# A change to a kernel

A Trainium2 kernel in Tile. Each change is traced through the code before it is run; then its result is given, and at the end why.

## The reference

~~~python
import numpy as np
import jax
import jax.numpy as jnp
def _softmax(x, axis=-1):
    return jax.nn.softmax(x, axis=axis)
def _gelu(x):
    return jax.nn.gelu(x, approximate=True)
def _silu(x):
    return jax.nn.silu(x)
def _sigmoid(x):
    return jax.nn.sigmoid(x)
def _layernorm(x, axis=-1, eps=1e-05):
    m = jnp.mean(x, axis=axis, keepdims=True)
    v = jnp.var(x, axis=axis, keepdims=True)
    return (x - m) / jnp.sqrt(v + eps)
def _scatter_add(tgt, idx, src, axis=0):
    return tgt.at[idx].add(src)
def _segment_sum(src, seg, n):
    return jax.ops.segment_sum(src, seg, n)
kernel_name = 'mk_seq_postln_d1_jaxref_r8_3449e5'
def setup_inputs(seed: int=0):
    np.random.seed(seed)
    _w = jnp.asarray
    def _L0_attn_setup():
        import jax, jax.numpy as jnp
        import numpy as np
        import math
        N_EMBD = 256
        N_HEAD = 16
        RATIO_KV = 4
        N_HEAD_KV = N_HEAD // RATIO_KV
        HEAD_DIM = N_EMBD // N_HEAD
        def alibi_slopes(n_heads):
            def pow2_slopes(n):
                start = 2 ** (-2 ** (-(math.log2(n) - 3)))
                return [start * start ** i for i in range(n)]
            if math.log2(n_heads).is_integer():
                return jnp.array(pow2_slopes(n_heads), dtype=jnp.float32)
            cp2 = 2 ** math.floor(math.log2(n_heads))
            base = pow2_slopes(cp2)
            if n_heads <= 2 * cp2:
                s = base + base[0::2]
            else:
                s = base + base[0::2] + base[1::2]
            return jnp.array(s[:n_heads], dtype=jnp.float32)
        key = jax.random.key(seed)
        ks = jax.random.split(key, 5)
        B, T = (4, 256)
        scale = 1.0 / math.sqrt(N_EMBD)
        x = jax.random.normal(ks[0], (B, T, N_EMBD), dtype=jnp.float32)
        Wq = jax.random.normal(ks[1], (N_EMBD, N_EMBD), dtype=jnp.float32) * scale
        Wk = jax.random.normal(ks[2], (N_EMBD, N_HEAD_KV * HEAD_DIM), dtype=jnp.float32) * scale
        Wv = jax.random.normal(ks[3], (N_EMBD, N_HEAD_KV * HEAD_DIM), dtype=jnp.float32) * scale
        Wo = jax.random.normal(ks[4], (N_EMBD, N_EMBD), dtype=jnp.float32) * scale
        return {'x': x, 'Wq': Wq, 'Wk': Wk, 'Wv': Wv, 'Wo': Wo}
    _L0_attn_in = _L0_attn_setup()
    def _L0_ffn_setup():
        import jax, jax.numpy as jnp
        import numpy as np
        E, H, I = (8, 256, 512)
        TOP_K = 1
        B, S = (1, 256)
        key = jax.random.key(seed)
        ks = jax.random.split(key, 7)
        std = 0.02
        return {'hidden_states': jax.random.normal(ks[0], (B, S, H), dtype=jnp.float32), 'router_w': jax.random.normal(ks[1], (E, H), dtype=jnp.float32) * std, 'gate_up_proj': jax.random.normal(ks[2], (E, H, 2 * I), dtype=jnp.float32) * std, 'down_proj': jax.random.normal(ks[3], (E, I, H), dtype=jnp.float32) * std, 'shared_gate_w': jax.random.normal(ks[4], (H, I), dtype=jnp.float32) * std, 'shared_up_w': jax.random.normal(ks[5], (H, I), dtype=jnp.float32) * std, 'shared_down_w': jax.random.normal(ks[6], (I, H), dtype=jnp.float32) * std}
    _L0_ffn_in = _L0_ffn_setup()
    _d = {'L0_attn_x': _L0_attn_in['x'], 'L0_attn_Wq': _L0_attn_in['Wq'], 'L0_attn_Wk': _L0_attn_in['Wk'], 'L0_attn_Wv': _L0_attn_in['Wv'], 'L0_attn_Wo': _L0_attn_in['Wo'], 'L0_ffn_router_w': _L0_ffn_in['router_w'], 'L0_ffn_gate_up_proj': _L0_ffn_in['gate_up_proj'], 'L0_ffn_down_proj': _L0_ffn_in['down_proj'], 'L0_ffn_shared_gate_w': _L0_ffn_in['shared_gate_w'], 'L0_ffn_shared_up_w': _L0_ffn_in['shared_up_w'], 'L0_ffn_shared_down_w': _L0_ffn_in['shared_down_w']}
    _x0 = _d['L0_attn_x']
    _d['L0_attn_x'] = jax.random.normal(jax.random.fold_in(jax.random.key(seed), 1), (2, 1024, 256), dtype=_x0.dtype)
    del _x0
    return _d
def reference(L0_attn_x, L0_attn_Wq, L0_attn_Wk, L0_attn_Wv, L0_attn_Wo, L0_ffn_router_w, L0_ffn_gate_up_proj, L0_ffn_down_proj, L0_ffn_shared_gate_w, L0_ffn_shared_up_w, L0_ffn_shared_down_w):
    def _L0_attn_ref(x, Wq, Wk, Wv, Wo):
        import jax, jax.numpy as jnp
        import numpy as np
        import math
        N_EMBD = 256
        N_HEAD = 16
        RATIO_KV = 4
        N_HEAD_KV = N_HEAD // RATIO_KV
        HEAD_DIM = N_EMBD // N_HEAD
        def alibi_slopes(n_heads):
            def pow2_slopes(n):
                start = 2 ** (-2 ** (-(math.log2(n) - 3)))
                return [start * start ** i for i in range(n)]
            if math.log2(n_heads).is_integer():
                return jnp.array(pow2_slopes(n_heads), dtype=jnp.float32)
            cp2 = 2 ** math.floor(math.log2(n_heads))
            base = pow2_slopes(cp2)
            if n_heads <= 2 * cp2:
                s = base + base[0::2]
            else:
                s = base + base[0::2] + base[1::2]
            return jnp.array(s[:n_heads], dtype=jnp.float32)
        B, T, C = x.shape
        rep = N_HEAD // N_HEAD_KV
        q = (x @ Wq).reshape(B, T, N_HEAD, HEAD_DIM).transpose(0, 2, 1, 3)
        k = (x @ Wk).reshape(B, T, N_HEAD_KV, HEAD_DIM).transpose(0, 2, 1, 3)
        v = (x @ Wv).reshape(B, T, N_HEAD_KV, HEAD_DIM).transpose(0, 2, 1, 3)
        k = jnp.repeat(k, rep, axis=1)
        v = jnp.repeat(v, rep, axis=1)
        scale = 1.0 / math.sqrt(HEAD_DIM)
        att = jnp.einsum('bhqd,bhkd->bhqk', q, k) * scale
        slopes = alibi_slopes(N_HEAD)
        pos = jnp.arange(T)
        rel = pos[None, :] - pos[:, None]
        alibi = slopes[:, None, None] * rel[None, :, :].astype(jnp.float32)
        alibi = jnp.repeat(alibi, rep, axis=0)[:N_HEAD]
        att = att + alibi[None]
        causal = jnp.triu(jnp.full((T, T), -jnp.inf, dtype=jnp.float32), k=1)
        att = att + causal[None, None]
        att = jax.nn.softmax(att.astype(jnp.float32), axis=-1).astype(q.dtype)
        y = jnp.einsum('bhqk,bhkd->bhqd', att, v)
        y = y.transpose(0, 2, 1, 3).reshape(B, T, C)
        return y @ Wo
    def _L0_ffn_ref(hidden_states, router_w, gate_up_proj, down_proj, shared_gate_w, shared_up_w, shared_down_w):
        import jax, jax.numpy as jnp
        import numpy as np
        E, H, I = (8, 256, 512)
        TOP_K = 1
        B, S = (1, 256)
        orig_shape = hidden_states.shape
        x = hidden_states.reshape(-1, H)
        T = x.shape[0]
        logits = x @ router_w.T
        top_vals, top_idx = jax.lax.top_k(logits, TOP_K)
        scores = jnp.full_like(logits, -jnp.inf)
        scores = scores.at[jnp.arange(T)[:, None], top_idx].set(top_vals)
        scores = jax.nn.sigmoid(scores.astype(jnp.float32)).astype(logits.dtype)
        xr = x[None, :, :] * scores.T[:, :, None]
        gate_up = jnp.einsum('eth,ehf->etf', xr, gate_up_proj)
        gate, up = jnp.split(gate_up, 2, axis=-1)
        routed = jnp.einsum('etf,efh->eth', up * jax.nn.silu(gate), down_proj)
        routed_sum = routed.sum(axis=0)
        shared = jax.nn.silu(x @ shared_gate_w) * (x @ shared_up_w) @ shared_down_w
        return (shared + routed_sum).reshape(orig_shape)
    x = L0_attn_x
    x = _layernorm(x + _L0_attn_ref(x, L0_attn_Wq, L0_attn_Wk, L0_attn_Wv, L0_attn_Wo), axis=-1)
    x = _layernorm(x + _L0_ffn_ref(x, L0_ffn_router_w, L0_ffn_gate_up_proj, L0_ffn_down_proj, L0_ffn_shared_gate_w, L0_ffn_shared_up_w, L0_ffn_shared_down_w), axis=-1)
    return x
_drawn_inputs = setup_inputs
def setup_inputs(seed=0):
    import zlib
    import numpy as np
    out = dict(_drawn_inputs(seed))
    spreads = {}
    factors = {'L0_ffn_router_w': 6.582,
     'L0_ffn_gate_up_proj': 6.186,
     'L0_ffn_down_proj': 6.175,
     'L0_ffn_shared_gate_w': 8.0,
     'L0_ffn_shared_up_w': 8.0,
     'L0_ffn_shared_down_w': 8.0}
    for name, (base, spread) in spreads.items():
        noise = np.random.default_rng([zlib.crc32(name.encode()), seed]).standard_normal(out[name].shape)
        drawn = base * np.exp(spread * noise) if base else spread * noise
        out[name] = jnp.asarray(drawn.astype(out[name].dtype))
    for name, factor in factors.items():
        out[name] = (out[name] * factor).astype(out[name].dtype)
    return out
~~~

## The kernel

This version passes the check below. Parts that the changes do not touch are left out, as marked.

~~~python
from contextlib import ExitStack
import concourse.bass as bass
import concourse.tile as tile
from concourse import mybir
from concourse.bass import ts
from concourse.masks import make_identity
from concourse._compat import with_exitstack
F32 = mybir.dt.float32
I32 = mybir.dt.int32
AF = mybir.ActivationFunctionType
ALU = mybir.AluOpType
AX = mybir.AxisListType
PSUM = bass.MemoryType.PSUM
P = 128
N_HEAD = 16
N_KV = 4
REP = N_HEAD // N_KV
HD = 16
PAD = 32
ROW_POS = 0
ROW_MAX = 1
ROW_HEAD = 16
EPS = 1e-5
MASKED = -3.0e38
LEAD = 10
MANUAL = {
# ... lines 27 to 31 left out
def alibi_slopes():
    start = 2.0 ** (-(2.0 ** (-(4 - 3))))
    return [start * start**i for i in range(N_KV)]
# ... lines 35 to 50 left out
):
    nc = tc.nc
    B, T, C = x.shape
    E, _, F2 = gate_up.shape
    FF = F2 // 2
    KC = C // P
    FC = FF // P
    QT = T // P
    NTT = B * QT
    TB = 512
    TPB = TB // P
    HALF = N_KV // 2
    OWN = 2
    NO = NTT - OWN
    SOON = 4
    SLOTS = (E * OWN + NO) * P
    ROW = C + 4
    NUM, WT = C, C + 1
    GROUPS = [(0, QT), (QT + TPB, TPB), (QT, TPB)]
# ... lines 70 to 72 left out
    const = ctx.enter_context(tc.tile_pool(name="const", bufs=1))
    stat = ctx.enter_context(tc.tile_pool(name="stat", bufs=4))
    attn_scope = ExitStack()
    acon = attn_scope.enter_context(tc.tile_pool(name="acon", bufs=1))
    xs = const.tile([P, NTT, ROW], F32, tag="xs", name="xs")
    wq_raw = acon.tile([P, KC, C], F32, tag="wq_raw", name="wq_raw")
    wk_raw = acon.tile([P, KC, N_KV * HD], F32, tag="wk_raw", name="wk_raw")
    wv_sb = acon.tile([P, KC, N_KV * HD], F32, tag="wv", name="wv_sb")
    wo_sb = acon.tile([P, KC, C], F32, tag="wo", name="wo_sb")
    rw_raw = acon.tile([E, C], F32, tag="rw_raw", name="rw_raw")
# ... lines 83 to 90 left out
    sh_gu = const.tile([P, KC, F2], F32, tag="sh_gu", name="sh_gu")
    sh_d = const.tile([P, FC, C], F32, tag="sh_d", name="sh_d")
# ... lines 93 to 96 left out
    for i in range(2):
        m = acon.tile([P, REP, N_KV, PAD], F32, tag=f"mneg{i}", name=f"mneg{i}")
        nc.gpsimd.memset(m, 0.0)
        mnegs.append(m)
    ident = const.tile([P, P], F32, tag="ident", name="ident")
    make_identity(nc, ident)
    neg_half = const.tile([P, 1], F32, tag="neg_half", name="neg_half")
    nc.gpsimd.memset(neg_half, -0.5)
    wq_pad = acon.tile([P, KC, REP, N_KV, PAD], F32, tag="wq_pad", name="wq_pad")
    wk_pad = acon.tile([P, KC, N_KV, PAD], F32, tag="wk_pad", name="wk_pad")
    nc.vector.memset(wk_pad, 0.0)
    nc.vector.memset(wq_pad, 0.0)
    for c in range(KC):
        nc.vector.tensor_scalar_mul(
            wq_pad[:, c, :, :, ROW_HEAD : ROW_HEAD + HD],
            wq_raw[:, c, :].rearrange("p (g r d) -> p r g d", g=N_KV, d=HD),
            scale,
        )
# ... lines 115 to 118 left out
    rowsel = acon.tile([P, 2], F32, tag="rowsel", name="rowsel")
    qbias = acon.tile([P, 1], F32, tag="qbias", name="qbias")
    slopes = acon.tile([P, N_KV], F32, tag="slopes", name="slopes")
    nc.vector.tensor_reduce(rowsel[:, 0:1], ident[:, ROW_POS::PAD], AX.X, ALU.add)
    nc.vector.tensor_reduce(rowsel[:, 1:2], ident[:, ROW_MAX::PAD], AX.X, ALU.add)
    for g, slope in enumerate(alibi_slopes()):
        nc.vector.tensor_scalar_mul(
            slopes[:, g : g + 1], ident[:, g * PAD + ROW_POS : g * PAD + ROW_POS + 1], slope
        )
    nc.vector.tensor_reduce(qbias, slopes, AX.X, ALU.add)
    kaug = acon.tile([P, T], F32, tag="kaug", name="kaug")
    nc.gpsimd.iota(
        kaug, [[1, T]], base=0, channel_multiplier=0, allow_small_or_imprecise_dtypes=True
    )
    nc.vector.tensor_scalar(kaug, kaug, rowsel[:, 0:1], rowsel[:, 1:2], ALU.mult, ALU.add)
    vs = []
    for b in range(B):
        v = acon.tile([P, QT, N_KV, PAD], F32, tag=f"v{b}", name=f"v_{b}")
        nc.gpsimd.memset(v, 0.0)
        nc.gpsimd.memset(v[:, :, :, HD : HD + 1], 1.0)
        vs.append(v)
    iota_e = const.tile([P, E], F32, tag="iota_e", name="iota_e")
    nc.gpsimd.iota(
        iota_e, [[1, E]], base=0, channel_multiplier=0, allow_small_or_imprecise_dtypes=True
    )
    ones = const.tile([P, P], F32, tag="ones", name="ones")
    nc.gpsimd.memset(ones, 1.0)
    before = const.tile([P, P], F32, tag="before", name="before")
    nc.gpsimd.affine_select(
        out=before,
        in_=ones,
        pattern=[[1, P]],
        compare_op=ALU.is_gt,
        fill=0.0,
        base=0,
        channel_multiplier=-1,
    )
    hot = const.tile([P, NTT, E], F32, tag="hot", name="hot")
    top = const.tile([P, NTT], F32, tag="top", name="top")
    first_e = const.tile([P, NTT], F32, tag="first_e", name="first_e")
    rank_f = const.tile([P, NTT], F32, tag="rank_f", name="rank_f")
    slots = const.tile([P, NTT], I32, tag="slots", name="slots")
    slots2 = const.tile([P, NTT], I32, tag="slots2", name="slots2")
    cum = const.tile([P, NTT + 1, E], F32, tag="cum", name="cum")
    nc.gpsimd.memset(cum[:, 0], 0.0)
    more_e = const.tile([P, NO], I32, tag="more_e", name="more_e")
    how_many = const.tile([P, 1], I32, tag="how_many", name="how_many")
    x1T = const.tile([P, KC, NTT * P], F32, tag="x1T", name="x1T")
    rwT = acon.tile([P, KC, E], F32, tag="rwT", name="rwT")
    logits = const.tile([P, NTT, E], F32, tag="logits", name="logits")
    slot_x = tc.dram_tile([SLOTS, ROW], F32, name="slot_x")
    z_dram = tc.dram_tile([NTT * P, C], F32, name="z_dram")
    slot_xt = slot_x.rearrange("(n p) c -> p n c", p=P)
    nc.gpsimd.iota(
        xs[:, :, NUM : NUM + 1].bitcast(I32), [[P, NTT], [0, 1]], base=0, channel_multiplier=1
    )
    nc.gpsimd.memset(xs[:, :, WT + 1 :], 0.0)
    def layernorm(t):
        st = stat.tile([P, nc.vector.BN_STATS_DIM], F32, tag="bn", name="bn")
        mv = stat.tile([P, nc.vector.BN_AGGR_DIM], F32, tag="mv", name="mv")
        rstd = stat.tile([P, 1], F32, tag="rstd", name="rstd")
        nc.vector.bn_stats(st, t)
        nc.vector.bn_aggr(mv, st)
        nc.vector.tensor_scalar_add(rstd, mv[:, 1:2], EPS)
        nc.gpsimd.tensor_tensor(rstd, rstd, neg_half, ALU.pow)
        return lambda: nc.vector.tensor_scalar(
            t, t, mv[:, 0:1], rstd, ALU.subtract, ALU.mult
        )
    def scatter(to, rows, index, last, group):
        inst = nc.gpsimd.indirect_dma_start(
            out=to,
            out_offset=bass.IndirectOffsetOnAxis(ap=index, axis=0),
            in_=rows,
            in_offset=None,
            bounds_check=last,
            oob_is_err=False,
        )
        tc.declare_no_dep(inst.ins, group=group, reason="rows differ")
        tc.add_to_no_dep_group(group, inst.ins)
    def scatter_x(tt, index):
        scatter(slot_x, xs[:, tt, :], index, SLOTS - 1, "x")
    with (
        tc.tile_pool(name="xT", bufs=1) as xTp,
        tc.tile_pool(name="qk", bufs=2) as qkp,
        tc.tile_pool(name="probT", bufs=4) as ptp,
        tc.tile_pool(name="rowmax", bufs=2) as mp,
        tc.tile_pool(name="y", bufs=2) as yp,
        tc.tile_pool(name="rt", bufs=1) as rtp,
        tc.tile_pool(name="sh", bufs=1) as shp,
        tc.tile_pool(name="ps_st", bufs=3, space=PSUM) as ps_st,
        tc.tile_pool(name="ps_y", bufs=1, space=PSUM) as ps_y,
        tc.tile_pool(name="ps_m", bufs=1, space=PSUM) as ps_m,
        tc.manual_schedule(engines=MANUAL),
    ):
        qT, kT, xT = {}, {}, {}
        empty = shp.tile([P, ROW], F32, tag="th", name="empty")
        nc.gpsimd.memset(empty, 0.0)
        nc.gpsimd.memset(empty[:, NUM : NUM + 1].bitcast(I32), NTT * P)
        nc.sync.dma_start(out=slot_xt, in_=empty.unsqueeze(1).broadcast_to([P, SLOTS // P, ROW]))
        def pj_tile(name):
            return ps_m.tile([P, 512], F32, tag="m", name=name)
        def own_tiles(b, xTb):
            xT[b] = xTb
            kT[b] = qkp.tile([P, T], F32, tag="kT", name=f"kT_{b}")
            qT[b] = qkp.tile([P, REP, T], F32, tag="qT", name=f"qT_{b}")
        def project(dst, b, w, cols):
            for c in range(KC):
                nc.tensor.matmul(
                    dst, lhsT=w(c), rhs=xT[b][:, c, cols], start=(c == 0), stop=(c == KC - 1)
                )
        def wq_of(r):
            return lambda c: wq_pad[:, c, r].rearrange("p g d -> p (g d)")
        def wk_of(c):
            return wk_pad[:, c].rearrange("p g d -> p (g d)")
        def turn_x(b, i):
            if b not in xT:
                xTb = ptp.tile([P, KC, T], F32, tag="pT", name=f"xT_{b}")
                own_tiles(b, xTb)
            tp = ps_st.tile([P, KC, 512], F32, tag="st", name="xtp")
            for c in range(KC):
                for j in range(4):
                    nc.tensor.transpose(tp[:, c, ts(j, P)], xs[:, b * QT + i + j, ts(c, P)], ident)
            nc.scalar.copy(xT[b][:, :, i * P : (i + 4) * P], tp)
        def do_kv(b, i):
            cols = slice(i * P, (i + 4) * P)
            pj = ps_st.tile([P, 2, 512], F32, tag="st", name="kvpj")
            project(pj[:, 0], b, wk_of, cols)
            nc.vector.tensor_add(kT[b][:, cols], pj[:, 0], kaug[:, cols])
            pv = pj[:, 1, : 4 * N_KV * HD].rearrange("p (j g d) -> p j g d", j=4, d=HD)
            for j in range(4):
                for c in range(KC):
                    nc.tensor.matmul(
                        pv[:, j].rearrange("p g d -> p (g d)"),
                        lhsT=xT[b][:, c, ts(i + j, P)],
                        rhs=wv_sb[:, c, :],
                        start=(c == 0),
                        stop=(c == KC - 1),
                    )
            nc.scalar.copy(vs[b][:, i : i + 4, :, 0:HD], pv)
        def do_q(b, r, i):
            cols = slice(i * P, (i + 4) * P)
            pj = ps_st.tile([P, 2, 512], F32, tag="st", name="qpj")
            for j in range(2):
                project(pj[:, j], b, wq_of(r + j), cols)
                nc.scalar.activation(qT[b][:, r + j, cols], pj[:, j], AF.Identity, bias=qbias)
        def projections():
            halves = [(b, i) for b in range(B) for i in range(0, QT, 4)][1:]
            pieces = [(4, lambda h=halves[0]: turn_x(*h))]
            for h, after in zip(halves, [*halves[1:], None]):
                pieces.append((11, lambda h=h: do_kv(*h)))
                pieces.append((14, lambda h=h: do_q(h[0], 0, h[1])))
                if after:
                    pieces.append((4, lambda h=after: turn_x(*h)))
                pieces.append((14, lambda h=h: do_q(h[0], 2, h[1])))
            return pieces
        def first_projections():
            own_tiles(0, xTp.tile([P, KC, T], F32, tag="xT", name="xT_0"))
            cols = slice(0, 512)
            warm = ps_st.tile([P, 2, 512], F32, tag="st", name="warm")
            zeros = mnegs[0].rearrange("p r g d -> p (r g d)")
            for i in range(2):
                nc.tensor.matmul(warm[:, i], lhsT=zeros[:, :P], rhs=zeros, start=True, stop=True)
            tp = ps_st.tile([P, KC, 512], F32, tag="st", name="xtp0")
            for c in range(KC):
                for j in range(4):
                    nc.tensor.transpose(tp[:, c, ts(j, P)], xs[:, j, ts(c, P)], ident)
            nc.scalar.copy(xT[0][:, 0, cols], tp[:, 0])
            nc.vector.tensor_copy(xT[0][:, 1, cols], tp[:, 1])
            do_kv(0, 0)
            for r in range(0, REP, 2):
                do_q(0, r, 0)
        def s_units(b, qt):
            units = [(0, REP, qt, 1)]
            done = 0
            while done < qt:
                n = 4 if qt - done >= 4 else 2 if qt - done >= 2 else 1
                units += [(r, 4 // n, done, n) for r in range(0, REP, 4 // n)]
                done += n
            return [(b, qt, *u) for u in units]
        rowmax, parts = {}, {}
        def start_s(unit, h):
            b, qt, r0, nr, key, n = unit
            if (b, qt) not in rowmax:
                rowmax[b, qt] = (
                    mp.tile([P, N_KV, REP, P], F32, tag="diag", name="diag"),
                    mp.tile([P, N_KV, REP, 4], F32, tag="past", name="past", bufs=6),
# ... lines 305 to 307 left out
            sp = ps_st.tile([P, HALF, 512], F32, tag="st", name="s_ps")
            mms = []
            for r in range(nr):
                for j in range(HALF):
                    rows = slice((h * HALF + j) * PAD, (h * HALF + j + 1) * PAD)
                    mms.append(
                        lambda r=r, j=j, rows=rows: nc.tensor.matmul(
                            sp[:, j, r * n * P : (r + 1) * n * P],
                            lhsT=qT[b][rows, r0 + r, ts(qt, P)],
                            rhs=kT[b][rows, key * P : (key + n) * P],
                            start=True,
                            stop=True,
                        )
                    )
            return sp, mms
        def end_s(unit, h, sp, last):
            b, qt, r0, nr, key, n = unit
            diag, past = rowmax[b, qt]
            gs = slice(h * HALF, (h + 1) * HALF)
            if key != qt:
                nc.vector.tensor_reduce(
                    past[:, gs, r0 : r0 + nr, parts[b, qt][key]],
                    sp.rearrange("p j (r k) -> p j r k", r=nr),
                    AX.X,
                    ALU.max,
                    negate=True,
                )
                return
            nc.scalar.copy(diag[:, gs].rearrange("p g r k -> p g (r k)"), sp)
            if last:
                nc.gpsimd.affine_select(
                    out=diag,
                    in_=diag,
                    pattern=[[0, REP * N_KV], [-1, P]],
                    compare_op=ALU.is_ge,
                    fill=MASKED,
                    base=0,
                    channel_multiplier=1,
                )
                for k in range(2):
                    ks = slice(k * HALF, (k + 1) * HALF)
                    at(
                        slot + 2 + k,
                        lambda ks=ks: nc.vector.tensor_reduce(
                            past[:, ks, :, 0], diag[:, ks], AX.X, ALU.max, negate=True
                        ),
                    )
        qS = {}
        def join_maxima(b, qt):
            past = rowmax.pop((b, qt))[1]
            nc.vector.tensor_reduce(
                mnegs[qt % 2][:, :, :, ROW_MAX].rearrange("p r g -> p g r"),
                past[:, :, :, : len(parts[b, qt])],
                AX.X,
                ALU.min,
            )
        def spread_maxima(b, qt):
            mT = ps_m.tile([P, REP, P], F32, tag="m", name="mT")
            for r in range(REP):
                nc.tensor.transpose(
                    mT[:, r, :], mnegs[qt % 2][:, r].rearrange("p g d -> p (g d)"), ident
                )
            q = mp.tile([P, REP, P], F32, tag="qS", name="qS")
            nc.vector.tensor_add(q, qT[b][:, :, ts(qt, P)], mT)
            qS[b, qt] = q
        probs, yTs = {}, {}
        def start_t(b, qt, kt, h):
            tp = ps_st.tile([P, HALF, 512], F32, tag="st", name="t_ps")
            mms = []
            for j in range(HALF):
                rows = slice((h * HALF + j) * PAD, (h * HALF + j + 1) * PAD)
                mms.append(
                    lambda j=j, rows=rows: nc.tensor.matmul(
                        tp[:, j, :],
                        lhsT=kT[b][rows, ts(kt, P)],
                        rhs=qS[b, qt][rows].rearrange("p r q -> p (r q)"),
                        start=True,
                        stop=True,
                    )
                )
            return tp, mms
        def end_t(b, qt, kt, h, tp):
            if (b, qt, kt) not in probs:
                if kt == qt:
                    p = ptp.tile([P, N_KV, 512], F32, tag="pD", name="pD", bufs=2)
                else:
                    p = ptp.tile([P, N_KV, 512], F32, tag="pT", name="pT")
                probs[b, qt, kt] = p
            p = probs[b, qt, kt][:, h * HALF : (h + 1) * HALF, :]
            if kt != qt:
                nc.scalar.activation(p, tp, AF.Exp)
                return
            nc.scalar.copy(p, tp)
            nc.gpsimd.affine_select(
                out=p,
                in_=p,
                pattern=[[0, HALF * REP], [1, P]],
                compare_op=ALU.is_ge,
                fill=MASKED,
                base=0,
                channel_multiplier=-1,
            )
            at(slot + 1, lambda: nc.scalar.activation(p, p, AF.Exp))
        def product(b, qt, kt, start, stop):
            p = probs.pop((b, qt, kt))
            if start:
                yTs[b, qt] = ps_y.tile([P, 512], F32, tag="y", name="yT")
            for g in range(N_KV):
                nc.tensor.matmul(
                    yTs[b, qt][g * PAD : (g + 1) * PAD],
                    lhsT=vs[b][:, kt, g, :],
                    rhs=p[:, g, :],
                    start=start,
                    stop=stop,
                )
            if stop:
                posts.append([slot + 1, finish(b, qt)])
                posts[-1].append(next(posts[-1][1]))
        def finish(b, qt):
            tt = b * QT + qt
            y_raw = yp.tile([P, REP, P], F32, tag="y_raw", name="y_raw")
            y_n = yp.tile([P, N_KV, REP, HD], F32, tag="y_n", name="y_n")
            y_nT = yp.tile([P, KC, P], F32, tag="y_nT", name="y_nT")
            nc.scalar.copy(y_raw.rearrange("p r q -> p (r q)"), yTs.pop((b, qt)))
            yield 2, 1
            yq = ps_m.tile([P, REP, N_KV, PAD], F32, tag="m", name="yq")
            for r in range(REP):
                nc.tensor.transpose(yq[:, r].rearrange("p g d -> p (g d)"), y_raw[:, r, :], ident)
            rs = stat.tile([P, REP, N_KV], F32, tag="rs", name="rs")
            nc.vector.reciprocal(rs, yq[:, :, :, HD])
            nc.vector.tensor_mul(
                y_n.rearrange("p g r d -> p r g d"),
                yq[:, :, :, 0:HD],
                rs.unsqueeze(3).broadcast_to([P, REP, N_KV, HD]),
            )
            yield 1, 1
            tp = ps_m.tile([P, KC, P], F32, tag="m", name="ytp")
            for c in range(KC):
                nc.tensor.transpose(
                    tp[:, c, :], y_n.rearrange("p g r d -> p (g r d)")[:, ts(c, P)], ident
                )
            nc.scalar.copy(y_nT, tp)
            yield 4, 1
            o_ps = ps_m.tile([P, C], F32, tag="m", name="o_ps")
            for c in range(KC):
# ... lines 453 to 457 left out
            def end_norm():
                if norm:
                    norm.pop()()
            if s_queue:
                at(slot + 2, end_norm)
                yield 1, 4
            else:
                end_norm()
                yield 1, 1
            end_norm()
            tp = ps_m.tile([P, KC, P], F32, tag="m", name="x1tp")
            for c in range(KC):
                nc.tensor.transpose(tp[:, c, :], xs[:, tt, ts(c, P)], ident)
            nc.scalar.copy(x1T[:, :, ts(tt, P)], tp)
            yield 2, 1
            lg = ps_m.tile([P, E], F32, tag="m", name="lg")
            for c in range(KC):
# ... lines 475 to 483 left out
        def route(k):
            t0, n = GROUPS[k]
            k0 = sum(g[1] for g in GROUPS[:k])
            full = [P, n, E]
            ts_ = slice(t0, t0 + n)
            hot_, top_, first_, rank_ = hot[:, ts_], top[:, ts_], first_e[:, ts_], rank_f[:, ts_]
            nc.vector.tensor_reduce(top_, logits[:, ts_], AX.X, ALU.max)
            nc.scalar.activation(xs[:, ts_, WT], top_, AF.Exp, scale=-1.0)
            nc.vector.tensor_tensor(
                hot_, logits[:, ts_], top_.unsqueeze(2).broadcast_to(full), ALU.is_equal
            )
            nc.vector.tensor_scalar_mul(hot_, hot_, -float(E))
            nc.vector.tensor_add(hot_, hot_, iota_e.unsqueeze(1).broadcast_to(full))
            nc.vector.tensor_reduce(first_, hot_, AX.X, ALU.min)
            nc.vector.tensor_tensor(
                hot_, hot_, first_.unsqueeze(2).broadcast_to(full), ALU.is_equal
            )
            for t in range(n):
                nc.vector.tensor_add(cum[:, k0 + t + 1], cum[:, k0 + t], hot[:, t0 + t])
            nc.vector.tensor_scalar_add(xs[:, ts_, WT], xs[:, ts_, WT], 1.0)
            nc.vector.reciprocal(xs[:, ts_, WT], xs[:, ts_, WT])
            yield 2, 2
            rank = ps_m.tile([P, QT, E], F32, tag="m", name="rank")[:, :n]
            rank2 = rank.rearrange("p t e -> p (t e)")
            nc.tensor.matmul(
                rank2, lhsT=before, rhs=hot_.rearrange("p t e -> p (t e)"), start=True, stop=False
            )
            nc.tensor.matmul(
# ... lines 512 to 514 left out
                start=False,
                stop=True,
            )
            place_f = rtp.tile([P, QT, E], F32, tag="place_f", name="place_f")[:, :n]
            slot_f = rtp.tile([P, QT], F32, tag="slot_f", name="slot_f")[:, :n]
            past_f = rtp.tile([P, QT], F32, tag="past_f", name="past_f")[:, :n]
            nc.vector.tensor_mul(place_f, rank, hot_)
            nc.vector.tensor_reduce(rank_, place_f, AX.X, ALU.add)
            nc.vector.tensor_scalar(
                past_f, rank_, float(OWN * P), float(SLOTS), ALU.is_ge, ALU.mult
            )
            nc.vector.tensor_scalar(first_, first_, float(E), float(OWN * P), ALU.add, ALU.mult)
# ... lines 527 to 531 left out
        def shared_pieces(tb):
            h = []
            def gate_and_up(f):
                if not h:
                    h.append(mp.tile([P, FC, TB], F32, tag="diag", name="h_sh"))
                gu = ps_st.tile([P, 2, TB], F32, tag="st", name="gu_sh")
# ... lines 538 to 547 left out
                th = shp.tile([P, TB], F32, tag="th", name="th")
# ... lines 549 to 555 left out
            def down(i):
                dp = ps_st.tile([P, 2, TB], F32, tag="st", name="dp_sh")
# ... lines 558 to 566 left out
                for j in range(2):
                    tt = tb * TPB + i + j
                    z = shp.tile([P, C], F32, tag="z", name="z_sh", bufs=2)
# ... lines 570 to 575 left out
        steps, first = [], {}
        for b, qt in order:
# ... lines 578 to 580 left out
        slot = 0
        deferred, posts, products = [], [], []
        seen, routed = set(), 0
        tail = [p for tb in (0, 1, 3) for p in shared_pieces(tb)]
        def at(when, what):
            deferred.append((when, what))
        def run(*bursts):
            bursts = [list(m) for m in bursts]
            while any(bursts):
                for m in bursts:
                    for mm in m[:HALF]:
                        mm()
                    del m[:HALF]
        def after_burst():
            for d in [d for d in deferred if d[0] <= slot]:
                deferred.remove(d)
                d[1]()
        def advance(p):
            p[2] = next(p[1], None)
            if p[2] is None:
                posts.remove(p)
            else:
                p[0] = slot + p[2][1]
        def pieces(room):
            while room > 0:
                for p in posts:
                    if p[0] <= slot and p[2][0] <= room:
                        room -= p[2][0] + 2
                        advance(p)
                        break
                else:
                    return
        def maxima():
            n = 0
            for k in order:
                if slot == 2 * first[k] - 3:
                    join_maxima(*k)
                if slot == 2 * first[k] - 2:
                    spread_maxima(*k)
                    n += 1
            return n
        def gap(room):
            nonlocal slot
            after_burst()
            if products and products[0][0] <= slot:
                product(*products.pop(0)[1])
                room -= 4
            room -= 4 * maxima()
            pieces(room)
            slot += 1
        def wide_gap(n):
            nonlocal slot, routed
            after_burst()
            if routed < len(GROUPS):
                t0, k = GROUPS[routed]
                if seen.issuperset(range(t0, t0 + k)):
                    posts.append([slot, route(routed)])
                    posts[-1].append(next(posts[-1][1]))
                    routed += 1
            if products and products[0][0] <= slot + 1:
                product(*products.pop(0)[1])
            if len(posts) > 2:
                advance(posts[0])
            maxima()
            pieces(4)
            slot += 1
            for _ in range(min(n, len(tail))):
                tail.pop(0)()
            after_burst()
            maxima()
            pieces(5)
            slot += 1
        first_projections()
        rps = ps_m.tile([P, KC, E], F32, tag="m", name="rps")
        for c in range(KC):
            nc.tensor.transpose(rps[:, c, :], rw_raw[:, ts(c, P)], ident[:E, :E])
        nc.vector.tensor_copy(rwT, rps)
        fill = projections()
        total = left = sum(p[0] for p in fill)
        slot = -LEAD
        for k in range(LEAD):
            unit = s_queue.pop(0)
            sps = [start_s(unit, h) for h in range(2)]
            run(*[m for _, m in sps])
            for h in range(2):
                end_s(unit, h, sps[h][0], h == 1)
            while fill and left * LEAD > total * (LEAD - 1 - k):
                left -= fill[0][0]
                fill.pop(0)[1]()
            gap(0)
        for n, (b, qt, kt) in enumerate(steps):
            last = n + 1 == len(steps) or steps[n + 1][:2] != (b, qt)
            made = []
            if kt != qt:
                made.append((2 * n + 2, (b, qt, kt, kt == 0, False)))
            if last:
                ready = max(2 * n + 2, 2 * first[b, qt] + 4)
                made.append((ready, (b, qt, qt, qt == 0, True)))
            if s_queue:
                unit = s_queue.pop(0)
                for h in range(2):
                    t = start_t(b, qt, kt, h)
                    s = start_s(unit, 1 - h)
                    run(t[1], s[1])
                    end_t(b, qt, kt, h, t[0])
                    end_s(unit, 1 - h, s[0], h == 1)
                    if h == 1:
                        products += made
                    gap(6)
            else:
                t = [start_t(b, qt, kt, h) for h in range(2)]
                run(t[0][1], t[1][1])
                for h in range(2):
                    end_t(b, qt, kt, h, t[h][0])
                products += made
                wide_gap(1)
# ... lines 697 to 702 left out
    with (
        tc.tile_pool(name="wgu", bufs=1) as wgup,
        tc.tile_pool(name="zt", bufs=1) as zp,
        tc.tile_pool(name="h", bufs=2) as hp,
        tc.tile_pool(name="act", bufs=2) as actp,
        tc.tile_pool(name="slot", bufs=4) as slp,
        tc.tile_pool(name="ps_gu", bufs=2, space=PSUM) as ps_gu,
        tc.tile_pool(name="ps_d", bufs=2, space=PSUM) as ps_d,
        tc.tile_pool(name="ps_t", bufs=2, space=PSUM) as ps_t,
        tc.tile_pool(name="rt2", bufs=1) as rtp,
        tc.manual_schedule(engines=MANUAL | {mybir.EngineType.SP}),
    ):
        wgu = wgup.tile([P, E, KC, F2], F32, tag="wgu", name="wgu")
        wd = wgup.tile([P, E, FC, C], F32, tag="wd", name="wd")
        def load(e):
            nc.sync.dma_start(out=wgu[:, e], in_=gate_up[e].rearrange("(c p) f -> p c f", p=P))
            nc.sync.dma_start(out=wd[:, e], in_=down[e].rearrange("(c p) n -> p c n", p=P))
        zts = []
        for i in range(4):
            z = zp.tile([P, OWN, C], F32, tag=f"zt{i}", name=f"zt{i}")
            nc.gpsimd.memset(z, 0.0)
            zts.append(z)
        def place_more():
            upto = rtp.tile([P, E, E], F32, tag="upto", name="upto")
            nc.gpsimd.memset(upto, 1.0)
            nc.gpsimd.affine_select(
                out=upto,
                in_=upto,
                pattern=[[1, E], [-1, E]],
                compare_op=ALU.is_ge,
                fill=0.0,
                base=0,
                channel_multiplier=0,
            )
            def iota(n, step, base, name):
                t = rtp.tile([P, n], F32, tag=name, name=name)
                nc.gpsimd.iota(
                    t,
                    [[step, n]],
                    base=base,
                    channel_multiplier=0,
                    allow_small_or_imprecise_dtypes=True,
                )
                return t
# ... lines 747 to 749 left out
            count = ps_t.tile([P, E], F32, tag="t", name="count")
            nc.tensor.matmul(count, lhsT=ones, rhs=cum[:, NTT], start=True, stop=True)
            n_e = rtp.tile([P, E], F32, tag="n_e", name="n_e")
            many = rtp.tile([P, E, NO], F32, tag="many", name="many")
            ends = rtp.tile([P, E], F32, tag="ends", name="ends")
            begin = rtp.tile([P, E], F32, tag="begin", name="begin")
            pairs = rtp.tile([P, E, E], F32, tag="pairs", name="pairs")
            further = rtp.tile([P, E], F32, tag="further", name="further")
            jump = rtp.tile([P, NTT], F32, tag="jump", name="jump")
            past_f = rtp.tile([P, NTT], F32, tag="past_f", name="past_f")
            place_f = rtp.tile([P, NTT, E], F32, tag="place_a", name="place_a")
# ... lines 761 to 786 left out
            past_e = rtp.tile([P, NO, E], F32, tag="many", name="past_e")
            tile_f = rtp.tile([P, NO], F32, tag="tile_f", name="tile_f")
# ... lines 789 to 799 left out
        def shared(tb):
            xin = x1T[:, :, ts(tb, TB)]
            h = hp.tile([P, FC, TB], F32, tag="h", name="h")
            for f in range(FC):
                gp = ps_gu.tile([P, TB], F32, tag="g", name="gp")
                up = ps_gu.tile([P, TB], F32, tag="u", name="up")
# ... lines 806 to 814 left out
                sg = actp.tile([P, TB], F32, tag="sg", name="sg")
# ... lines 816 to 818 left out
        def shared_down(tb, h):
            for i in range(TPB):
                dp = ps_d.tile([P, C], F32, tag="d", name="dp")
# ... lines 822 to 830 left out
                z = actp.tile([P, C], F32, tag="z", name="z")
                nc.vector.tensor_add(z, xs[:, tt, :C], dp)
                nc.sync.dma_start(out=z_dram[ts(tt, P), :], in_=z)
        def fetch(first, n):
            row = slp.tile([P, n, ROW], F32, tag="row", name="row")
            nc.sync.dma_start(out=row, in_=slot_xt[:, first : first + n])
            return row
# ... lines 838 to 851 left out
        def weigh(row, n):
            for i in range(n):
                nc.vector.tensor_scalar_mul(
                    row[:, i, :C], row[:, i, :C], row[:, i, WT : WT + 1]
                )
        def turn(row, n):
            tp = ps_t.tile([P, KC, n, P], F32, tag="t", name="xtp")
            for i in range(n):
                for c in range(KC):
                    nc.tensor.transpose(tp[:, c, i, :], row[:, i, ts(c, P)], ident)
            xT = slp.tile([P, KC, n * P], F32, tag="xT", name="slot_xT", bufs=2)
            nc.scalar.copy(xT, tp.rearrange("p c n q -> p c (n q)"))
            return xT
# ... lines 865 to 879 left out
        def gate_and_up(xT, e):
            h = hp.tile([P, FC, OWN * P], F32, tag="h", name="slot_h")
            for f in range(0, FC, 2):
                gp = ps_gu.tile([P, 2, OWN * P], F32, tag="g", name="gp")
                up = ps_gu.tile([P, 2, OWN * P], F32, tag="u", name="up")
# ... lines 885 to 895 left out
                sg = actp.tile([P, 2, OWN * P], F32, tag="sg", name="sg")
# ... lines 897 to 899 left out
        def down_and_norm(row, z, h, e):
            def dps(i):
                dp = ps_d.tile([P, C], F32, tag="d", name="dp")
                for f in range(FC):
                    nc.tensor.matmul(
                        dp,
                        lhsT=h[:, f, ts(i, P)],
                        rhs=wd[:, e, f, :],
                        start=(f == 0),
                        stop=(f == FC - 1),
                    )
                return dp
            norm_and_store(row, z, OWN, dps)
        def gate_and_up_more(xT, e):
            gp = ps_gu.tile([P, FF], F32, tag="g", name="gp")
            up = ps_gu.tile([P, FF], F32, tag="u", name="up")
# ... lines 916 to 924 left out
            sg = actp.tile([P, FF], F32, tag="sg", name="sg")
            nc.scalar.activation(sg, gp, AF.Silu)
            h = slp.tile([P, FF], F32, tag="more_h", name="more_h", bufs=2)
            nc.vector.tensor_mul(h, sg, up)
            return h
        def turn_h(h):
            tp = ps_t.tile([P, FC, P], F32, tag="t", name="htp")
            for f in range(FC):
                nc.tensor.transpose(tp[:, f, :], h[:, ts(f, P)], ident)
            hT = slp.tile([P, FC, P], F32, tag="hT", name="slot_hT", bufs=2)
            nc.scalar.copy(hT, tp)
            return hT
        def down_and_norm_more(row, z, hT, e):
            def dps(i):
                dp = ps_d.tile([P, C], F32, tag="d", name="dp")
                for f in range(FC):
                    nc.tensor.matmul(
                        dp,
                        lhsT=hT[:, f, :],
                        rhs=wd[:, bass.ds(e, 1), f, :],
                        start=(f == 0),
                        stop=(f == FC - 1),
                    )
                return dp
            norm_and_store(row, z, 1, dps)
        def expert_of(j):
            return nc.values_load(
                more_e[0:1, j : j + 1],
                engines=(mybir.EngineType.PE,),
                min_val=0,
                max_val=E - 1,
                skip_runtime_bounds_check_because="a count of at most E, bounded by E - 1",
            )
# ... lines 958 to 1021 left out
_INS = [
# ... lines 1023 to 1034 left out
_OUTS = [((2, 1024, 256), "float32")]
def kernel(**inputs):
# ... lines 1037 to 1043 left out
    for name in _INS:
        a = _np.ascontiguousarray(inputs[name])
        arrays[f"in_{name}_dram"] = a
        args.append(
            nc.dram_tensor(
# ... lines 1049 to 1051 left out
    for i, (shape, dtype) in enumerate(_OUTS):
        dt = _mybir.dt.from_np(_np.dtype(dtype))
        args.append(nc.dram_tensor(f"out_{i}_dram", shape, dt, kind="ExternalOutput").ap())
# ... lines 1055 to 1060 left out
~~~

## The check

Each version is built for the chip and then run in the instruction-level simulator with its race detector on. The run must end, and the outputs must be finite and agree with the reference within bounds. A version can fail by a data race, a semaphore race, a deadlock, NaN or inf, wrong values, a read of memory that it has not written, or a refusal by the build. The simulator fills memory that was never written with NaN and refuses most reads of bytes that still belong to an earlier tile. Tile gives a tile its slot at its first write; tiles of one tag take their slots in the order in which the code first writes them, while other ready work may be reordered; a deadlock over slots is found when the kernel is built.

## Change 1, to the kernel above

~~~diff
--- before.py
+++ after.py
@@ -131,6 +131,17 @@
         kaug, [[1, T]], base=0, channel_multiplier=0, allow_small_or_imprecise_dtypes=True
     )
     nc.vector.tensor_scalar(kaug, kaug, rowsel[:, 0:1], rowsel[:, 1:2], ALU.mult, ALU.add)
+    causal = acon.tile([P, P], F32, tag="causal", name="causal")
+    nc.gpsimd.memset(causal, -MASKED)
+    nc.gpsimd.affine_select(
+        out=causal,
+        in_=causal,
+        pattern=[[-1, P]],
+        compare_op=ALU.is_ge,
+        fill=MASKED,
+        base=0,
+        channel_multiplier=1,
+    )
     vs = []
     for b in range(B):
         v = acon.tile([P, QT, N_KV, PAD], F32, tag=f"v{b}", name=f"v_{b}")
@@ -243,7 +254,6 @@
             cols = slice(i * P, (i + 4) * P)
             pj = ps_st.tile([P, 2, 512], F32, tag="st", name="kvpj")
             project(pj[:, 0], b, wk_of, cols)
-            nc.vector.tensor_add(kT[b][:, cols], pj[:, 0], kaug[:, cols])
             pv = pj[:, 1, : 4 * N_KV * HD].rearrange("p (j g d) -> p j g d", j=4, d=HD)
             for j in range(4):
                 for c in range(KC):
@@ -254,16 +264,17 @@
                         start=(c == 0),
                         stop=(c == KC - 1),
                     )
+            nc.vector.tensor_add(kT[b][:, cols], pj[:, 0], kaug[:, cols])
             nc.scalar.copy(vs[b][:, i : i + 4, :, 0:HD], pv)
         def do_q(b, r, i):
             cols = slice(i * P, (i + 4) * P)
             pj = ps_st.tile([P, 2, 512], F32, tag="st", name="qpj")
             for j in range(2):
                 project(pj[:, j], b, wq_of(r + j), cols)
-                nc.scalar.activation(qT[b][:, r + j, cols], pj[:, j], AF.Identity, bias=qbias)
+            nc.scalar.activation(qT[b][:, r : r + 2, cols], pj, AF.Identity, bias=qbias)
+        halves = [(b, i) for b in range(B) for i in range(0, QT, 4)][1:]
         def projections():
-            halves = [(b, i) for b in range(B) for i in range(0, QT, 4)][1:]
-            pieces = [(4, lambda h=halves[0]: turn_x(*h))]
+            pieces = []
             for h, after in zip(halves, [*halves[1:], None]):
                 pieces.append((11, lambda h=h: do_kv(*h)))
                 pieces.append((14, lambda h=h: do_q(h[0], 0, h[1])))
@@ -285,8 +296,9 @@
             nc.scalar.copy(xT[0][:, 0, cols], tp[:, 0])
             nc.vector.tensor_copy(xT[0][:, 1, cols], tp[:, 1])
             do_kv(0, 0)
-            for r in range(0, REP, 2):
-                do_q(0, r, 0)
+            do_q(0, 0, 0)
+            do_q(0, 2, 0)
+            turn_x(*halves[0])
         def s_units(b, qt):
             units = [(0, REP, qt, 1)]
             done = 0
@@ -333,25 +345,30 @@
                     negate=True,
                 )
                 return
-            nc.scalar.copy(diag[:, gs].rearrange("p g r k -> p g (r k)"), sp)
-            if last:
+            if not last:
+                nc.vector.tensor_tensor(
+                    diag[:, gs].rearrange("p g r k -> p (g r) k"),
+                    sp.rearrange("p j (r k) -> p (j r) k", r=REP),
+                    causal.unsqueeze(1).broadcast_to([P, HALF * REP, P]),
+                    ALU.min,
+                )
+            else:
+                nc.scalar.copy(diag[:, gs].rearrange("p g r k -> p g (r k)"), sp)
                 nc.gpsimd.affine_select(
-                    out=diag,
-                    in_=diag,
-                    pattern=[[0, REP * N_KV], [-1, P]],
+                    out=diag[:, gs],
+                    in_=diag[:, gs],
+                    pattern=[[0, REP * HALF], [-1, P]],
                     compare_op=ALU.is_ge,
                     fill=MASKED,
                     base=0,
                     channel_multiplier=1,
                 )
-                for k in range(2):
-                    ks = slice(k * HALF, (k + 1) * HALF)
-                    at(
-                        slot + 2 + k,
-                        lambda ks=ks: nc.vector.tensor_reduce(
-                            past[:, ks, :, 0], diag[:, ks], AX.X, ALU.max, negate=True
-                        ),
-                    )
+            at(
+                slot + 1 + last,
+                lambda: nc.vector.tensor_reduce(
+                    past[:, gs, :, 0], diag[:, gs], AX.X, ALU.max, negate=True
+                ),
+            )
         qS = {}
         def join_maxima(b, qt):
             past = rowmax.pop((b, qt))[1]
@@ -394,20 +411,17 @@
                     p = ptp.tile([P, N_KV, 512], F32, tag="pT", name="pT")
                 probs[b, qt, kt] = p
             p = probs[b, qt, kt][:, h * HALF : (h + 1) * HALF, :]
-            if kt != qt:
-                nc.scalar.activation(p, tp, AF.Exp)
-                return
-            nc.scalar.copy(p, tp)
-            nc.gpsimd.affine_select(
-                out=p,
-                in_=p,
-                pattern=[[0, HALF * REP], [1, P]],
-                compare_op=ALU.is_ge,
-                fill=MASKED,
-                base=0,
-                channel_multiplier=-1,
-            )
-            at(slot + 1, lambda: nc.scalar.activation(p, p, AF.Exp))
+            nc.scalar.activation(p, tp, AF.Exp)
+            if kt == qt:
+                nc.gpsimd.affine_select(
+                    out=p,
+                    in_=p,
+                    pattern=[[0, HALF * REP], [1, P]],
+                    compare_op=ALU.is_ge,
+                    fill=0.0,
+                    base=0,
+                    channel_multiplier=-1,
+                )
         def product(b, qt, kt, start, stop):
             p = probs.pop((b, qt, kt))
             if start:
@@ -463,7 +477,7 @@
                 yield 1, 4
             else:
                 end_norm()
-                yield 1, 1
+                yield 1, 1 + slot % 2
             end_norm()
             tp = ps_m.tile([P, KC, P], F32, tag="m", name="x1tp")
             for c in range(KC):
~~~

### Trace

1. The hunks in order.
   - Setup: new tile `causal` [128,128] in `acon` (512 B per partition), filled by memset and `affine_select`.
   - `do_kv`: the add into `kT` moves after the V matmuls.
   - `do_q`: one two-bank activation replaces two.
   - `halves` moves outward, and the first `turn_x` moves into `first_projections`.
   - `end_s`: the first half is masked by VectorE `min`, the second by copy plus `affine_select`. The reduces go to `slot + 1 + last`.
   - `end_t`: Exp now comes first, then a select with fill 0.0. The deferred Exp is gone.
   - `finish`: the delay becomes `1 + slot % 2`.

2. `causal`. The memset writes 3.0e38. The select keeps it where `partition - column >= 0` and fills -3.0e38 elsewhere. Partition is the query and column is the key, so allowed keys get `min(s, 3e38) = s` and later keys get -3e38. Both values are finite in fp32. All 128x128 elements are written before the first `tensor_tensor`. 512 B is small growth.

3. `do_kv`. `pj[:, 0]` and `pj[:, 1]` are separate 2 KiB banks of one tile. The K projection finishes bank 0 with `stop=(c == KC - 1)`, and the V groups use bank 1 with 4*64 = 256 columns. The late add reads bank 0, which no V matmul writes. The `kaug` columns are the same. The move changes time only.

4. `do_q`. With `r=0` the activation reads `pj` [128,2,512] and writes `qT[b][:, 0:2, cols]` [128,2,512]; with `r=2` it writes 2:4. `cols` is 512 wide for i=0 and i=4. The Trainium skill's advanced details allow one instruction to read several PSUM banks. The operand has one PSUM input, and `qbias` is [P,1]. Both projections are traced before it, so both halves are written.

5. Is x turned before it is needed? `halves` is (0,4), (1,0), (1,4). `turn_x(0,4)` finds `xT[0]` already owned and writes columns 512..1023. `projections()` then starts with `do_kv(0,4)`, which reads them. Later turns stay in the list ahead of their `do_kv`. The queue total falls from 129 to 125. In the lead loop:
   - k=0: the old list finishes turn(0,4) and kv(0,4) (15 >= 12.9). The new one reaches 11, continues since 11 < 12.5, and reaches 25, so q(0,4) is one trip earlier.
   - k=1: old 29, new 25, the same pieces done.
   - k=2: old 47, new 43.
   - k=3: old 58, new 54.
   - k=5: old 90, new 86.
   - k=9: both are empty.
   
   No projection arrives later than it did relative to a unit.

6. Pool slots. `ps_st` holds 3 tiles of 2 banks, and `ps_y` and `ps_m` hold one bank each: 8 banks, unchanged. The additional turn uses a `st` tile and releases it after the ScalarE copy. Its reader does not wait on anything later, so no slot cycle appears there.

7. `end_s` shapes. The diagonal unit is `(0, REP, qt, 1)`, so `sp` [128,2,512] becomes [128,8,128]. `diag[:, gs]` becomes the same, and the causal broadcast is [128,8,128]. VectorE has one PSUM input and one SBUF input, which the Trainium skill's PSUM page permits. GpSimd touches only SBUF `diag`. Its pattern [8,128] matches REP*HALF = 8.

8. Are the two halves complete before the join? In the lead both halves share a slot s: reduces fall at s+1 and s+2, formerly s+2 and s+3. In the steady loop half 1 is masked at s with its reduce at s+1; half 0 is masked at s+1 with its reduce at s+3, where the old pair sat at s+3 and s+4. Each lambda captures this call's `gs`, `past` and `diag`. `after_burst()` precedes `maxima()` in a gap. Every reduce is traced no later than before, so `past[..., 0]` is filled in time for a join that had been in time.

9. `end_t` order. Exp writes `p`, the select rewrites it, and `product` is traced later in a gap. No deferred write remains to be missed. For 2 heads x 4 repeats x 128 queries the select keeps `query - key >= 0`, so the final zeros sit in the right triangle.

10. Does Exp stay in range before the mask? The maximum subtracted comes from allowed keys only, while `tp` includes later keys. `alibi_slopes()` gives start = 2^-0.5 = 0.7071 for group 0, and `kaug` adds the position k. For a diagonal tile's first query and last key the position term is 0.7071*127 = 89.80. fp32 Exp overflows past about 88.72. The argument is 89.80 + s(0,127) - s(0,0) for the very first query.

11. The size of s closes or opens this. x is normal, Wq and Wk are scaled by 1/16 over 256 terms, so q and k have unit spread. Their 16-term dot times 1/4 has spread near 1. The argument is thus about 89.8 with spread about 1.4. Distance 126 gives 89.10 and distance 125 gives 88.39. There are 2 batches, 8 tiles and 4 heads of slope 0.7071, so 64 pairs exist at distance 127 alone, with more at 126, 125 and 124. In later tiles the row maximum is somewhat higher because earlier keys join, yet many arguments still pass 88.72. Infinity is written into `p` for these inputs.

12. Is the infinity removed? `fill=0.0` selects it away at exactly those positions if the select replaces rather than multiplies, so products would be finite. It has still been produced by the ScalarE instruction. The earlier code masked with the finite -3.0e38 before Exp and never formed it. The Trainium skill does not say what this engine's Exp saturates to for large finite inputs.

13. `finish`. `slot % 2` only postpones a post by one slot in the tail. The PSUM tile of the next stage is claimed after the yield, so it holds nothing meanwhile. The final drain lines are left out. `end_norm` is idempotent through `if norm`.

14. Weighing. Ordering, shapes and banks close. The remaining fault is the overflow of step 11, met at the first diagonal tile of group 0 on every schedule. It fails if non-finite values on the way count; the select would hide it from the output. The forecast is a non-finite intermediate, with a pass as the alternative.

Verdict before the run: it produces NaN or inf (chance of passing: 36 in 100).

### Result

The version produced NaN or inf.

~~~text
NonfiniteError: dt.float32@t_ps_547_set:[[1024, 128], [1, 1024]]_acted has 12 nonfinite elements, 0.0091552734375%
~~~

## Trying a fix

Step 11 found it: on a diagonal tile the unmasked Exp meets arguments near 89.8. The message names the activation of `t_ps`, 1024 elements on each of 128 partitions; 12 of 131072 is its 0.00916 percent. The later select comes after the overflow.

~~~diff
--- before.py
+++ after.py
@@ -412,4 +412,7 @@
                 probs[b, qt, kt] = p
             p = probs[b, qt, kt][:, h * HALF : (h + 1) * HALF, :]
+            if kt == qt:
+                nc.vector.tensor_scalar(p, tp, 80.0, 0.0, ALU.min, ALU.add)
+                tp = p
             nc.scalar.activation(p, tp, AF.Exp)
             if kt == qt:
~~~

Allowed keys have arguments at most about 0, so a bound of 80 leaves them alone, while exp(80) is about 5.5e34 and finite. The select still zeroes later keys. VectorE now makes the first write of `pD` and waits for its slot; shapes, buffers and PSUM space are unchanged. The remaining risk is a scheduling conflict on VectorE or a fault hidden by the early stop. Chance of passing: 85 in 100.

The patched version passed the check.

The run confirms the bound before Exp; the patched version was not run on a chip. The patch cures the fault: Exp output stays finite and the select still writes the zeros. It gives up Exp straight from PSUM on diagonal tiles, since a VectorE pass over each half now comes first. Masking these scores with `MASKED` before Exp is another place to mend. That 80 leaves allowed keys alone rests on their subtracted maximum.

## Why change 1 failed

The rule that decides the case comes from the message: the output of this activation is tested as it is written, so a later overwrite does not help. Before the change, the select with `fill=MASKED` ran ahead of the deferred Exp, which therefore saw -3.0e38 at every later key.

On a chip the harm is likely nil, because the select would put 0.0 over every such element before `product` reads it. That is not run.

The trace in hindsight. The forecast was right, by the real cause. Steps 10 and 11 decided it. The queue totals, the 64 pairs, the 8 banks and the reduce slots hold when recounted.

The result settles the condition in step 14: a value formed before the select counts, even if it is overwritten. It does not settle step 14's claim that the first diagonal tile meets it, since the message names `t_ps_547` without its query tile. Step 13 left the final drain open, because its lines are left out. The patched version keeps the change's other hunks and passed, so no second fault showed in them.

To carry over. When a causal mask moves from before Exp to after it, bound the argument at the masked positions, with the position bias across the whole tile. The maximum taken over allowed keys does not cap them, and this check tests the Exp output itself.
